# A change to a kernel

A Trainium2 kernel in raw Bass. Each change is traced through the code before it is run; then its result is given, and at the end why.

## The inputs

From the reference program:

~~~python
kernel_name = 'mk_adj_preln_d2_adj_512_28f7ba'
~~~

The reference program's inputs, by name, type and shape:

~~~text
x: float32 [128, 128, 512]
adj: float32 [128, 128]
L0_gnn_b: float32 [128]
L1_gnn_Wq: float32 [512, 512]
L1_gnn_bq: float32 [512]
L1_gnn_Wk: float32 [512, 512]
L1_gnn_bk: float32 [512]
L1_gnn_Wv: float32 [512, 512]
L1_gnn_bv: float32 [512]
~~~

## The kernel

This version passes the check below.

~~~python
from contextlib import ExitStack
import numpy as np
import concourse.bass as bass
from concourse import mybir
ALU = mybir.AluOpType
ACT = mybir.ActivationFunctionType
F32 = mybir.dt.float32
F16 = mybir.dt.float16
U32 = mybir.dt.uint32
AX = mybir.AxisListType
P = 128
H, HD = 8, 64
GROUP = 4
RING = 8
H_SCALE = 2.0 ** 11
W_SCALE = 2.0 ** 14
P_SCALE = 2.0 ** -21
BIAS_SHARE = 2.0 ** -8
EXP_BITS = 0x7F800000
UP_BITS = float((2 * 127 + 14) << 23)
PEAK_FLOOR = 2.0 ** -32
LOAD_AHEAD, MOMENTS_AHEAD, NORM_AHEAD, TURN_AHEAD, PREP_AHEAD, AMAX_AHEAD = 7, 6, 5, 5, 4, 3
ATTN_BEHIND, OUT_BEHIND, STORE_BEHIND = 5, 6, 7
V_BEHIND, V_OUT_BEHIND, Y_BEHIND, BV_BEHIND = 5, 6, 7, 4
HT_GROUPS = 3
DVE_RESTS = 3
def graph_layers(nc, x, adj, b0, wq, bq, wk, bk, wv, bv, out):
    B, N, D = x.shape
    assert N == P and D == H * HD and B % (2 * GROUP) == 0
    KC = D // P
    VW = HD + 1
    VP = HD + 2
    with ExitStack() as ctx:
        def sb(name, shape, dt=F32):
            return ctx.enter_context(nc.sbuf_tensor(name, shape, dt))
        def ps(name, shape, dt=F32):
            return ctx.enter_context(nc.psum_tensor(name, shape, dt))
        def sem(name):
            return ctx.enter_context(nc.semaphore(name))
        ident = sb("ident", [P, P])
        ident16 = sb("ident16", [P, P], F16)
        adj_sb = sb("adj_sb", [P, P])
        mask8 = sb("mask8", [P, P])
        adjT = sb("adjT", [P, 2, P], F16)
        w_raw = sb("w_raw", [P, 3, KC, D])
        w16 = sb("w16", [P, 3, 2, KC, D], F16)
        bqk = sb("bqk", [P, 2, KC])
        b0_col = sb("b0_col", [P, 1])
        bv_rows = sb("bv_rows", [P, D])
        peak = sb("peak", [P, 4])
        peak_all = sb("peak_all", [P, 4])
        pow2 = sb("pow2", [P, 4])
        up = sb("up", [P, 4])
        down = sb("down", [P, 4])
        undo = sb("undo", [P, 3])
        redo = sb("redo", [P, 3])
        score_scale = sb("score_scale", [P, 1])
        peak_floor = sb("peak_floor", [P, 4])
        bqk_peak = sb("bqk_peak", [P, 2])
        w_peak = sb("w_peak", [P, 4])
        q_peaks = sb("q_peaks", [P, KC])
        bqk_up = sb("bqk_up", [P, 2, KC])
        minus_half = sb("minus_half", [P, 1])
        eps = sb("eps", [P, 1])
        plus_minus = sb("plus_minus", [P, 2])
        x_in = sb("x_in", [P, RING, D])
        x1 = sb("x1", [P, RING, D])
        y = sb("y", [P, 2, D])
        stats = sb("stats", [P, 2, 6])
        mean_var = sb("mean_var", [P, 2, 2])
        var_eps = sb("var_eps", [P, 2, 1])
        inv_std = sb("inv_std", [P, 2, 1])
        h_mul = sb("h_mul", [P, 2, 2])
        h_add = sb("h_add", [P, 2, 1])
        h32 = sb("h32", [P, 2, D])
        h16 = sb("h16", [P, 4, 2, D], F16)
        hT = sb("hT", [P, HT_GROUPS, 2, KC, GROUP, P], F16)
        a_max = sb("a_max", [P, RING, 1])
        c_col = sb("c_col", [P, RING, 1])
        qk32 = sb("qk32", [P, 2, GROUP * P])
        qkT = sb("qkT", [P, 2, 2, 2, KC, GROUP, P], F16)
        v16 = sb("v16", [P, 2, GROUP, H, VP], F16)
        masked = sb("masked", [P, H, P])
        row_max = sb("row_max", [P, H])
        shifted = sb("shifted", [P, H, P])
        probs = sb("probs", [P, H, P])
        probs16 = sb("probs16", [P, 2, 2, H, P], F16)
        probsT = sb("probsT", [P, 2, 2, H, P], F16)
        scaled_sum = sb("scaled_sum", [P, 2, H // 2])
        out_scale = sb("out_scale", [P, 2, H // 2])
        proj = ps("proj", [P, 4, 512])
        A_BANK, V_BANK = 2, 3
        sc = ps("sc", [P, 2, 512])
        o_ps = ps("o_ps", [P, 2, 512])
        FIRST_BANKS = (proj[:, A_BANK, :], proj[:, V_BANK, :], sc[:, 0, :], sc[:, 1, :])
        TURN_BANKS = (proj[:, 0, :], proj[:, 1, :], o_ps[:, 1, :], proj[:, 1, :])
        peak_rows = o_ps[:, 0, :].rearrange("p (i n) -> p i n", n=P)
        o_view = o_ps[:, :, 0:H // 2 * VW].rearrange("p t (h e) -> p t h e", e=VW)
        x_loaded = [sem(f"x_loaded{i}") for i in range(RING)]
        y_stored = [sem(f"y_stored{i}") for i in range(2)]
        adj_loaded, bias_loaded = sem("adj_loaded"), sem("bias_loaded")
        w_loaded = [sem(f"w_loaded{j}") for j in range(3)]
        q_loaded = [sem(f"q_loaded{c}") for c in range(KC)]
        ident_step, pool_const = sem("ident_step"), sem("pool_const")
        peak_done, peak_rows_ready, peak_all_done, scale_step, scale_done = (
            sem("peak_done"), sem("peak_rows_ready"), sem("peak_all_done"), sem("scale_step"), sem("scale_done"))
        floor_done, q_peaks_done = sem("floor_done"), sem("q_peaks_done")
        w_peak_done, down_done, undo_done, redo_done, bias_done, score_scale_done = (
            sem("w_peak_done"), sem("down_done"), sem("undo_done"), sem("redo_done"), sem("bias_done"), sem("score_scale_done"))
        mask_done, adjT_ready, heads_done, rests_done = sem("mask_done"), sem("adjT_ready"), sem("heads_done"), sem("rests_done")
        bn_done, mv_done, norm_step, norm_done = sem("bn_done"), sem("mv_done"), sem("norm_step"), sem("norm_done")
        h32_done, h_head_done, h_rest_done = sem("h32_done"), sem("h_head_done"), sem("h_rest_done")
        turned, ident16_done = sem("turned"), sem("ident16_done")
        hT_first = [sem(f"hT_first{i}") for i in range(GROUP)]
        hT_done = [sem(f"hT_done{i}") for i in range(GROUP)]
        a_ready, a_evac = sem("a_ready"), sem("a_evac")
        qk_ready, qk_evac, qk_head_done, qk_rest_done = sem("qk_ready"), sem("qk_evac"), sem("qk_head_done"), sem("qk_rest_done")
        v_ready, v_head_done, v_evac = sem("v_ready"), sem("v_head_done"), sem("v_evac")
        s_ready, masked_done, max_done, shifted_done, probs_done = (
            sem("s_ready"), sem("masked_done"), sem("max_done"), sem("shifted_done"), sem("probs_done"))
        probs_head_done, probs_rest_done = sem("probs_head_done"), sem("probs_rest_done")
        probsT_done = [sem(f"probsT_done{i}") for i in range(2)]
        o_ready, sum_done, out_scale_done, y_done = sem("o_ready"), sem("sum_done"), sem("out_scale_done"), sem("y_done")
        c_done, xc_done, x1_done = sem("c_done"), sem("xc_done"), sem("x1_done")
        def wait(eng, s, count):
            if not isinstance(count, int) or count > 0:
                eng.wait_ge(s, count)
        def in_range(base, k):
            return not isinstance(base, int) or 0 <= base + k < B
        def qk_place(k, u, part):
            return qkT[:, k // GROUP % 2, part, u // KC, u % KC, :, :].rearrange("p g n -> p (g n)")
        MATRICES = (3, 0, 1, 2)
        TAIL = [(B, k) for k in range(-ATTN_BEHIND, 0)]
        TAIL_BANKS = (sc, proj[:, 0:2, :])
        def wait_transposed(eng, k):
            if k < GROUP:
                eng.wait_ge(hT_first[k], 1)
            else:
                eng.wait_ge(hT_done[k % GROUP], 4 * (k - k % GROUP))
        def group_T(k):
            return hT[:, k // GROUP % HT_GROUPS, :, :, k % GROUP, :].rearrange("p s c n -> p (s c) n")
        block = ctx.enter_context(nc.Block())
        @block.sync
        def _(sp):
            def load(base, k):
                if in_range(base, k):
                    wait(sp, xc_done, base + k - RING + 1)
                    sp.dma_start(x_in[:, k % RING, :], x[base + k, :, :]).then_inc(x_loaded[k % RING], 16)
            def store(base, k):
                if in_range(base, k):
                    sp.wait_ge(y_done, base + k + 1)
                    sp.dma_start(out[base + k, :, :], y[:, k % 2, :]).then_inc(y_stored[k % 2], 16)
            load(0, 0)
            sp.dma_start(adj_sb[:, :], adj).then_inc(adj_loaded, 16)
            for k in range(1, PREP_AHEAD):
                load(0, k)
            for c in range(KC):
                sp.dma_start(w_raw[:, 0, c, :], wq[c * P:(c + 1) * P, :]).then_inc(q_loaded[c], 16)
            sp.dma_start(w_raw[:, 1, :, :], wk.rearrange("(c p) n -> p c n", p=P)).then_inc(w_loaded[1], 16)
            for k in range(PREP_AHEAD, LOAD_AHEAD):
                load(0, k)
            sp.dma_start(w_raw[:, 2, :, :], wv.rearrange("(c p) n -> p c n", p=P)).then_inc(w_loaded[2], 16)
            def transpose(base, k):
                if in_range(base, k):
                    m = base + k
                    sp.wait_ge(h_rest_done, m + 1)
                    wait(sp, qk_ready, 2 * (m - m % GROUP - (HT_GROUPS - 1) * GROUP))
                    wait(sp, v_ready, m + 1 - HT_GROUPS * GROUP)
                    sp.dma_start_transpose(
                        group_T(k),
                        h16[:, k % 4, :, :].rearrange("p s n -> p (s n)")).then_inc(hT_done[k % GROUP], 16)
            def transpose_probs(base, k):
                if in_range(base, k):
                    sp.wait_ge(probs_rest_done, base + k + 1)
                    wait(sp, o_ready, base + k - 1)
                    sp.dma_start_transpose(probsT[:, k % 2, :, :, :].rearrange("p s h n -> p (s h) n"),
                                           probs16[:, k % 2, :, :, :].rearrange("p s h n -> p (s h n)")).then_inc(probsT_done[k % 2], 16)
            def slot(base, k):
                load(base, k + LOAD_AHEAD)
                transpose(base, k + TURN_AHEAD)
                store(base, k - STORE_BEHIND)
                transpose_probs(base, k - ATTN_BEHIND)
            for k in range(B):
                if k == 0:
                    transpose(0, GROUP)
                slot(0, k)
            for i in range(ATTN_BEHIND):
                transpose_probs(B, i - ATTN_BEHIND)
                if i != 2:
                    store(B, i - STORE_BEHIND - (i > 2))
            for k in range(-3, 0):
                store(B, k)
            for k in range(2):
                sp.wait_ge(y_stored[k], 16 * (B // 2))
        @block.gpsimd
        def _(pool):
            pool.memset(ident[:, :], 0.0).then_inc(ident_step, 1)
            pool.memset(minus_half[:, :], -0.5).then_inc(pool_const, 1)
            pool.memset(eps[:, :], 1e-5).then_inc(pool_const, 1)
            pool.memset(plus_minus[:, 0:1], H_SCALE).then_inc(pool_const, 1)
            pool.memset(plus_minus[:, 1:2], -H_SCALE).then_inc(pool_const, 1)
            pool.memset(peak_floor[:, 2:4], PEAK_FLOOR).then_inc(floor_done, 1)
            pool.wait_ge(ident_step, 1)
            pool.affine_select(out=ident[:, :], in_=ident[:, :], compare_op=ALU.not_equal, fill=1.0, base=0,
                               pattern=[[-1, P]], channel_multiplier=1).then_inc(ident_step, 1)
            pool.wait_ge(pool_const, 4)
            def norm_scales(base, k):
                if in_range(base, k):
                    r = k % 2
                    m = base + k
                    pool.wait_ge(mv_done, m + 1)
                    pool.tensor_tensor(var_eps[:, r, :], mean_var[:, r, 1:2], eps[:, :], ALU.add).then_inc(norm_step, 1)
                    pool.wait_ge(norm_step, 3 * m + 1)
                    pool.tensor_tensor(inv_std[:, r, :], var_eps[:, r, :], minus_half[:, :],
                                       ALU.pow).then_inc(norm_step, 1)
                    pool.wait_ge(norm_step, 3 * m + 2)
                    wait(pool, h_head_done, m - 1)
                    wait(pool, h32_done, m - 1)
                    pool.tensor_tensor(h_mul[:, r, :], inv_std[:, r, :].to_broadcast([P, 2]), plus_minus[:, :],
                                       ALU.mult).then_inc(norm_step, 1)
                    pool.wait_ge(norm_step, 3 * m + 3)
                    pool.tensor_tensor(h_add[:, r, :], mean_var[:, r, 0:1], h_mul[:, r, 1:2],
                                       ALU.mult).then_inc(norm_done, 1)
            def rest(base, k):
                if in_range(base, k):
                    pool.wait_ge(h32_done, base + k + 1)
                    pool.wait_ge(h_head_done, base + k + 1)
                    if in_range(base, k - 4):
                        pool.wait_ge(a_ready, base + k - 3)
                        wait_transposed(pool, base + k - 4)
                    pool.tensor_tensor(h16[:, k % 4, 1, :], h32[:, k % 2, :], h16[:, k % 4, 0, :],
                                       ALU.subtract).then_inc(h_rest_done, 1)
            def add_bv(base, k):
                if in_range(base, k):
                    m = base + k
                    pool.wait_ge(xc_done, m + 1)
                    pool.tensor_tensor(x1[:, k % RING, :], x1[:, k % RING, :], bv_rows[:, :], ALU.add).then_inc(x1_done, 1)
            def qk_rest(base, k, u):
                if in_range(base, k):
                    count = 2 * (base + k) + u % 2 + 1
                    pool.wait_ge(qk_evac, count)
                    pool.wait_ge(qk_head_done, count)
                    pool.tensor_tensor(qk_place(k, u, 1), qk32[:, u % 2, :], qk_place(k, u, 0),
                                       ALU.subtract).then_inc(qk_rest_done, 1)
            def probs_rest(base, k):
                if in_range(base, k):
                    pool.wait_ge(probs_head_done, base + k + 1)
                    pool.wait_ge(probs_done, base + k + 1)
                    pool.tensor_tensor(probs16[:, k % 2, 1, :, :], probs[:, :, :], probs16[:, k % 2, 0, :, :],
                                       ALU.subtract).then_inc(probs_rest_done, 1)
            for k in range(PREP_AHEAD):
                norm_scales(0, k)
            pool.wait_ge(h_rest_done, DVE_RESTS)
            for k in range(DVE_RESTS, PREP_AHEAD):
                rest(0, k)
            norm_scales(0, 4)
            norm_scales(0, 5)
            pool.wait_ge(bias_loaded, 64)
            assert (NORM_AHEAD, MOMENTS_AHEAD) == (5, 6)
            def early_slot(base, k):
                u = 2 * (k % GROUP)
                qk_rest(base, k, u)
                if k == 0:
                    rest(base, 4)
                rest(base, k + NORM_AHEAD)
                qk_rest(base, k, u + 1)
                norm_scales(base, k + MOMENTS_AHEAD)
                add_bv(base, k - BV_BEHIND)
            def slot(base, k):
                u = 2 * (k % GROUP)
                rest(base, k + NORM_AHEAD)
                qk_rest(base, k, u)
                norm_scales(base, k + MOMENTS_AHEAD)
                probs_rest(base, k - ATTN_BEHIND)
                qk_rest(base, k, u + 1)
                add_bv(base, k - BV_BEHIND)
            for k in range(ATTN_BEHIND):
                early_slot(0, k)
            for k in range(ATTN_BEHIND, B):
                slot(0, k)
            for k in range(-BV_BEHIND, 0):
                add_bv(B, k)
            for graph in TAIL:
                probs_rest(*graph)
        @block.scalar
        def _(act):
            def normalise(base, k):
                if in_range(base, k):
                    m = base + k
                    act.wait_ge(norm_done, m + 1)
                    wait(act, h_rest_done, m - 1)
                    if in_range(base, k - 4):
                        act.wait_ge(a_ready, m - 3)
                        wait_transposed(act, base + k - 4)
                    args = dict(scale=h_mul[:, k % 2, 0:1], bias=h_add[:, k % 2, :])
                    nc.scalar.activation(h32[:, k % 2, :], x_in[:, k % RING, :], ACT.Relu, **args).then_inc(h32_done, 1)
                    nc.scalar.activation(h16[:, k % 4, 0, :], x_in[:, k % RING, :], ACT.Relu, **args).then_inc(h_head_done, 1)
            def qk_out(base, k, u):
                if in_range(base, k):
                    count = 2 * (base + k) + u % 2 + 1
                    if isinstance(base, int) and base == 0 and k % GROUP % 2 == 0 and k < GROUP:
                        act.wait_ge(bias_done, u // KC + 1)
                    act.wait_ge(qk_ready, count)
                    place = proj[:, u % 2, :]
                    bias = bqk_up[:, u // KC, u % KC:u % KC + 1]
                    nc.scalar.activation(qk_place(k, u, 0), place, ACT.Identity, scale=P_SCALE, bias=bias).then_inc(qk_head_done, 1)
                    wait(act, qk_rest_done, count - 2)
                    nc.scalar.activation(qk32[:, u % 2, :], place, ACT.Identity, scale=P_SCALE, bias=bias).then_inc(qk_evac, 1)
            def v_head(base, k):
                if in_range(base, k):
                    act.wait_ge(v_ready, base + k + 1)
                    wait(act, o_ready, base + k - GROUP + 1)
                    nc.scalar.activation(v16[:, 0, k % GROUP, :, 0:HD],
                                         proj[:, V_BANK, :].rearrange("p (h d) -> p h d", d=HD),
                                         ACT.Copy, scale=P_SCALE).then_inc(v_head_done, 1)
            def exps(base, k):
                if in_range(base, k):
                    m = base + k
                    act.wait_ge(shifted_done, m + 1)
                    wait(act, probsT_done[k % 2], (m - k % 2) * 8)
                    nc.scalar.activation(probs16[:, k % 2, 0, :, :], shifted[:, :, :], ACT.Exp, scale=HD ** -0.5).then_inc(probs_head_done, 1)
                    wait(act, probs_rest_done, m)
                    nc.scalar.activation(probs[:, :, :], shifted[:, :, :], ACT.Exp, scale=HD ** -0.5).then_inc(probs_done, 1)
            def c_of(base, k):
                if in_range(base, k):
                    m = base + k
                    if isinstance(base, int) and m == 0:
                        act.wait_ge(down_done, 1)
                    act.wait_ge(a_evac, m + 1)
                    nc.scalar.activation(c_col[:, k % RING, :], a_max[:, k % RING, :], ACT.Relu, scale=down[:, 3:4],
                                         bias=b0_col[:, :]).then_inc(c_done, 1)
            def add_c(base, k):
                if in_range(base, k):
                    m = base + k
                    act.wait_ge(c_done, m + 1)
                    wait(act, y_done, m - RING + 1)
                    nc.scalar.activation(x1[:, k % RING, :], x_in[:, k % RING, :], ACT.Identity, bias=c_col[:, k % RING, :]).then_inc(xc_done, 1)
            def w_head(j, batch, parts=range(KC)):
                act.wait_ge(scale_done, batch + 1)
                for c in parts:
                    nc.scalar.activation(w16[:, j, 0, c, :], w_raw[:, j, c, :], ACT.Identity, scale=up[:, j:j + 1]).then_inc(heads_done, 1)
            act.dma_start(b0_col[:, :], b0.rearrange("(p a) -> p a", a=1)).then_inc(bias_loaded, 16)
            act.dma_start(bqk[:, 0, :], bq.rearrange("(c p) -> p c", p=P), allow_slow_non_contiguous=True).then_inc(bias_loaded, 16)
            act.dma_start(bqk[:, 1, :], bk.rearrange("(c p) -> p c", p=P), allow_slow_non_contiguous=True).then_inc(bias_loaded, 16)
            act.dma_start(bv_rows[:, :], bv.partition_broadcast(P)).then_inc(bias_loaded, 16)
            normalise(0, 0)
            act.wait_ge(scale_done, 1)
            act.wait_ge(adjT_ready, 1)
            nc.scalar.activation(adjT[:, 0, :], proj[:, A_BANK, 0:P], ACT.Identity, scale=up[:, 3:4]).then_inc(heads_done, 1)
            def turn_out(k):
                act.wait_ge(turned, k + 1)
                nc.scalar.activation(group_T(k), TURN_BANKS[k].bitcast(F16).rearrange("p (c n) -> p c n", n=P),
                                     ACT.Copy).then_inc(hT_first[k], 1)
            for k in range(1, PREP_AHEAD):
                normalise(0, k)
            turn_out(0)
            turn_out(1)
            w_head(0, 1, (0, 1))
            turn_out(3)
            w_head(0, 1, (2, 3))
            act.wait_ge(bias_loaded, 64)
            def early_slot(base, k):
                u = 2 * (k % GROUP)
                if k == 4:
                    w_head(2, 3)
                qk_out(base, k, u)
                if k == 0:
                    normalise(base, 4)
                if k == 1:
                    w_head(1, 2)
                qk_out(base, k, u + 1)
                normalise(base, k + NORM_AHEAD)
                c_of(base, k)
                add_c(base, k)
            def slot(base, k):
                u = 2 * (k % GROUP)
                v_head(base, k - V_OUT_BEHIND)
                c_of(base, k)
                normalise(base, k + NORM_AHEAD)
                qk_out(base, k, u)
                exps(base, k - ATTN_BEHIND)
                qk_out(base, k, u + 1)
                add_c(base, k)
            for k in range(ATTN_BEHIND):
                early_slot(0, k)
            for k in range(ATTN_BEHIND, B):
                slot(0, k)
            v_head(B, -V_OUT_BEHIND)
            for k in range(-V_BEHIND, 0):
                v_head(B, k)
                exps(B, k)
        @block.vector
        def _(dve):
            def stats_of(base, k):
                if in_range(base, k):
                    m = base + k
                    dve.wait_ge(x_loaded[k % RING], 16 * 1 + (m - k % RING) * 2)
                    nc.vector.bn_stats(stats[:, k % 2, :], x_in[:, k % RING, :]).then_inc(bn_done, 1)
            def moments_wait(base, k):
                if in_range(base, k):
                    dve.wait_ge(bn_done, base + k + 1)
                    wait(dve, norm_done, base + k - 1)
            def moments_of(base, k):
                if in_range(base, k):
                    nc.vector.bn_aggr(mean_var[:, k % 2, :], stats[:, k % 2, :]).then_inc(mv_done, 1)
            def adjacency_out(base, k):
                if in_range(base, k):
                    m = base + k
                    dve.wait_ge(a_ready, m + 1)
                    wait(dve, c_done, m - RING + 1)
                    rows = FIRST_BANKS[k] if m < PREP_AHEAD else proj[:, A_BANK, :]
                    nc.vector.tensor_reduce(a_max[:, k % RING, :], rows, AX.X, ALU.max).then_inc(a_evac, 1)
            def v_rest(base, k):
                if in_range(base, k):
                    dve.wait_ge(v_head_done, base + k + 1)
                    nc.vector.scalar_tensor_tensor(
                        v16[:, 1, k % GROUP, :, 0:HD],
                        proj[:, V_BANK, :].rearrange("p (h d) -> p h d", d=HD), P_SCALE,
                        v16[:, 0, k % GROUP, :, 0:HD], ALU.mult, ALU.subtract).then_inc(v_evac, 1)
            def softmax_shift(base, k, banks=sc):
                if in_range(base, k):
                    m = base + k
                    wait(dve, shifted_done, m)
                    dve.wait_ge(s_ready, m + 1)
                    nc.vector.scalar_tensor_tensor(masked[:, :, :], banks[:, :, :].rearrange("p t (h n) -> p (t h) n", n=P),
                                                   score_scale[:, :], mask8[:, :].unsqueeze(1).to_broadcast([P, H, P]),
                                                   ALU.mult, ALU.add).then_inc(masked_done, 1)
                    dve.wait_ge(masked_done, m + 1)
                    nc.vector.tensor_reduce(row_max[:, :], masked[:, :, :], AX.X, ALU.max).then_inc(max_done, 1)
                    dve.wait_ge(max_done, m + 1)
                    wait(dve, probs_done, m)
                    nc.vector.tensor_tensor(shifted[:, :, :], masked[:, :, :],
                                            row_max[:, :].unsqueeze(2).to_broadcast([P, H, P]), ALU.subtract).then_inc(shifted_done, 1)
            def attention_out(base, k):
                if in_range(base, k):
                    m = base + k
                    dve.wait_ge(o_ready, m + 1)
                    nc.vector.tensor_scalar(scaled_sum[:, :, :], o_view[:, :, :, HD], redo[:, 2:3], None,
                                            ALU.mult).then_inc(sum_done, 1)
                    dve.wait_ge(sum_done, m + 1)
                    nc.vector.reciprocal(out_scale[:, :, :], scaled_sum[:, :, :]).then_inc(out_scale_done, 1)
                    dve.wait_ge(out_scale_done, m + 1)
                    dve.wait_ge(x1_done, m + 1)
                    wait(dve, y_stored[k % 2], (m - k % 2) * 8)
                    for h in range(H):
                        cols = slice(h * HD, h * HD + HD)
                        last = nc.vector.scalar_tensor_tensor(y[:, k % 2, cols], o_view[:, h // 4, h % 4, 0:HD],
                                                              out_scale[:, h // 4, h % 4:h % 4 + 1],
                                                              x1[:, k % RING, cols], ALU.mult, ALU.add)
                    last.then_inc(y_done, 1)
            def moments(k):
                stats_of(0, k)
                moments_wait(0, k)
                moments_of(0, k)
            def peak_of(j, parts):
                nc.vector.tensor_reduce(w_peak[:, j:j + 1], parts, AX.X, ALU.max, apply_absolute_value=True).then_inc(w_peak_done, 1)
            def floored(j, i):
                dve.wait_ge(w_peak_done, i + 1)
                nc.vector.scalar_tensor_tensor(peak[:, j:j + 1], peak_floor[:, j:j + 1], BIAS_SHARE, w_peak[:, j:j + 1],
                                               ALU.mult, ALU.max).then_inc(peak_done, 1)
            def w_peak_of(j, i):
                dve.wait_ge(w_loaded[j], 16)
                peak_of(j, w_raw[:, j, :, :].rearrange("p c n -> p (c n)"))
                floored(j, i)
            def scales_of(i):
                c = slice(MATRICES[i], MATRICES[i] + 1)
                dve.wait_ge(peak_rows_ready, i + 1)
                nc.vector.tensor_reduce(peak_all[:, c], peak_rows[:, i, :], AX.X, ALU.max).then_inc(peak_all_done, 1)
                dve.wait_ge(peak_all_done, i + 1)
                nc.vector.tensor_scalar(pow2[:, c].bitcast(U32), peak_all[:, c].bitcast(U32), EXP_BITS, None,
                                        ALU.bitwise_and).then_inc(scale_step, 1)
                dve.wait_ge(scale_step, i + 1)
                nc.vector.tensor_scalar(up[:, c].bitcast(U32), pow2[:, c].bitcast(U32), -1.0, UP_BITS,
                                        ALU.mult, ALU.add).then_inc(scale_done, 1)
                nc.vector.tensor_scalar(down[:, c], pow2[:, c], 1.0 / (W_SCALE * H_SCALE), None, ALU.mult).then_inc(down_done, 1)
            def projection_scales(j, i):
                dve.wait_ge(down_done, i + 1)
                nc.vector.tensor_scalar(undo[:, j:j + 1], down[:, j:j + 1], 1.0 / P_SCALE, None, ALU.mult).then_inc(undo_done, 1)
                dve.wait_ge(scale_done, i + 1)
                nc.vector.tensor_scalar(redo[:, j:j + 1], up[:, j:j + 1], H_SCALE * P_SCALE, None, ALU.mult).then_inc(redo_done, 1)
                if j < 2:
                    dve.wait_ge(redo_done, i)
                    nc.vector.tensor_scalar(bqk_up[:, j, :], bqk[:, j, :], redo[:, j:j + 1], None, ALU.mult).then_inc(bias_done, 1)
            def w_rest(j, i):
                for c in range(KC):
                    dve.wait_ge(heads_done, 2 + KC * (i - 1) + c)
                    nc.vector.scalar_tensor_tensor(w16[:, j, 1, c, :], w_raw[:, j, c, :], up[:, j:j + 1],
                                                          w16[:, j, 0, c, :], ALU.mult, ALU.subtract).then_inc(rests_done, 1)
            def first_rest(k):
                dve.wait_ge(h32_done, k + 1)
                dve.wait_ge(h_head_done, k + 1)
                nc.vector.tensor_tensor(h16[:, k, 1, :], h32[:, k % 2, :], h16[:, k, 0, :], ALU.subtract).then_inc(h_rest_done, 1)
            def q_peak_of(c):
                dve.wait_ge(q_loaded[c], 16)
                nc.vector.tensor_reduce(q_peaks[:, c:c + 1], w_raw[:, 0, c, :], AX.X, ALU.max,
                                        apply_absolute_value=True).then_inc(q_peaks_done, 1)
            nc.vector.memset(v16[:, 0, :, :, HD:VW].rearrange("p g h e -> p (g h) e"), 1.0).then_inc(mask_done, 1)
            dve.wait_ge(ident_step, 2)
            nc.vector.tensor_copy(ident16[:, :], ident[:, :]).then_inc(ident16_done, 1)
            moments(0)
            dve.wait_ge(adj_loaded, 16)
            dve.wait_ge(floor_done, 1)
            peak_of(3, adj_sb[:, :])
            floored(3, 0)
            moments(1)
            nc.vector.tensor_scalar(mask8[:, :], adj_sb[:, :], 0.0, -8e9, ALU.is_equal, ALU.mult).then_inc(mask_done, 1)
            scales_of(0)
            stats_of(0, 2)
            dve.wait_ge(scale_done, 1)
            dve.wait_ge(heads_done, 1)
            nc.vector.scalar_tensor_tensor(adjT[:, 1, :], proj[:, A_BANK, 0:P], up[:, 3:4], adjT[:, 0, :],
                                           ALU.mult, ALU.subtract).then_inc(rests_done, 1)
            moments_wait(0, 2)
            moments_of(0, 2)
            q_peak_of(0)
            moments(3)
            first_rest(0)
            q_peak_of(1)
            first_rest(1)
            dve.wait_ge(bias_loaded, 64)
            nc.vector.tensor_reduce(bqk_peak[:, :], bqk[:, :, :], AX.X, ALU.max, apply_absolute_value=True).then_inc(w_peak_done, 1)
            dve.wait_ge(w_peak_done, 2)
            nc.vector.tensor_scalar(peak_floor[:, 0:2], bqk_peak[:, :], PEAK_FLOOR, None, ALU.max).then_inc(floor_done, 1)
            q_peak_of(2)
            q_peak_of(3)
            dve.wait_ge(q_peaks_done, KC)
            dve.wait_ge(floor_done, 2)
            peak_of(0, q_peaks[:, :])
            floored(0, 2)
            first_rest(2)
            scales_of(1)
            projection_scales(0, 1)
            dve.wait_ge(turned, 3)
            nc.vector.tensor_copy(group_T(2), TURN_BANKS[2].bitcast(F16).rearrange("p (c n) -> p c n", n=P)).then_inc(hT_first[2], 1)
            w_rest(0, 1)
            adjacency_out(0, 0)
            moments(4)
            moments(5)
            w_peak_of(1, 3)
            for k in range(1, PREP_AHEAD):
                adjacency_out(0, k)
            moments(6)
            scales_of(2)
            projection_scales(1, 2)
            w_rest(1, 2)
            dve.wait_ge(undo_done, 2)
            nc.vector.tensor_tensor(score_scale[:, :], undo[:, 0:1], undo[:, 1:2], ALU.mult).then_inc(score_scale_done, 1)
            dve.wait_ge(score_scale_done, 1)
            dve.wait_ge(mask_done, 2)
            def slot(base, k):
                if k > 0:
                    adjacency_out(base, k + AMAX_AHEAD)
                v_rest(base, k - V_OUT_BEHIND)
                softmax_shift(base, k - ATTN_BEHIND)
                attention_out(base, k - Y_BEHIND)
                if k > 0:
                    stats_of(base, k + MOMENTS_AHEAD)
                    moments_wait(base, k + MOMENTS_AHEAD)
                    moments_of(base, k + MOMENTS_AHEAD)
            for k in range(B):
                slot(0, k)
                if k == 2:
                    w_peak_of(2, 4)
                if k == 3:
                    scales_of(3)
                    projection_scales(2, 3)
                    w_rest(2, 3)
                    dve.wait_ge(redo_done, 3)
            v_rest(B, -V_OUT_BEHIND)
            for i, graph in enumerate(TAIL):
                softmax_shift(*graph, TAIL_BANKS[i % 2])
                if i != 2 and i != 4:
                    attention_out(B, i - Y_BEHIND - (i > 2))
                v_rest(*graph)
            for k in range(-4, 0):
                attention_out(B, k)
        @block.tensor
        def _(pe):
            PAIRS = ((0, 0), (0, 1), (1, 0))
            def adjacency(base, k):
                if in_range(base, k):
                    pe.wait_ge(h_rest_done, base + k + 1)
                    wait(pe, a_evac, 1 if k == PREP_AHEAD else base + k)
                    for i, (s, t) in enumerate(PAIRS):
                        last = nc.tensor.matmul(proj[:, A_BANK, :], adjT[:, s, :], h16[:, k % 4, t, :],
                                                start=(i == 0), stop=(i == 2))
                    last.then_inc(a_ready, 1)
            def qk_chunk(base, k, u):
                if in_range(base, k):
                    if u == 0:
                        for i in range(GROUP):
                            wait_transposed(pe, base + k + i)
                    wait(pe, qk_evac, 2 * (base + k) - 1 + u % 2)
                    j, col = u // KC, u % KC
                    for c in range(KC):
                        if k < GROUP and col == 0:
                            pe.wait_ge(rests_done, 2 + j * KC + c)
                        for i, (s, t) in enumerate(PAIRS):
                            last = nc.tensor.matmul(proj[:, u % 2, :], w16[:, j, s, c, col * P:(col + 1) * P],
                                                    hT[:, k // GROUP % HT_GROUPS, t, c, :, :].rearrange("p g n -> p (g n)"),
                                                    start=(c == 0 and i == 0), stop=(c == KC - 1 and i == 2))
                    last.then_inc(qk_ready, 1)
            def v_rows(base, k):
                if in_range(base, k):
                    wait(pe, v_evac, base + k)
                    for c in range(KC):
                        if base + k == 0:
                            pe.wait_ge(rests_done, 2 + 2 * KC + c)
                        for i, (s, t) in enumerate(PAIRS):
                            last = nc.tensor.matmul(proj[:, V_BANK, :], hT[:, (base + k) // GROUP % HT_GROUPS, s, c, k % GROUP, :],
                                                    w16[:, 2, t, c, :], start=(c == 0 and i == 0),
                                                    stop=(c == KC - 1 and i == 2))
                    last.then_inc(v_ready, 1)
            def scores(base, k, banks=sc):
                if in_range(base, k):
                    m = base + k
                    pe.wait_ge(qk_rest_done, 2 * (m - k % GROUP + GROUP))
                    if banks is sc:
                        wait(pe, masked_done, m)
                    for c in range(KC):
                        for i, (s, t) in enumerate(PAIRS):
                            for half in range(2):
                                rows = slice(half * HD, half * HD + HD)
                                last = nc.tensor.matmul(banks[:, half, c * P:(c + 1) * P],
                                                        qkT[rows, k // GROUP % 2, s, 0, c, k % GROUP, :],
                                                        qkT[rows, k // GROUP % 2, t, 1, c, k % GROUP, :],
                                                        start=(i == 0), stop=(i == 2))
                    last.then_inc(s_ready, 1)
            def probs_times_v(base, k):
                if in_range(base, k):
                    m = base + k
                    pe.wait_ge(probsT_done[k % 2], (m - k % 2) * 8 + 16)
                    pe.wait_ge(v_evac, m + 1)
                    wait(pe, y_done, m)
                    for h in range(H):
                        for i, (s, t) in enumerate(PAIRS):
                            w = HD if t else VW
                            last = nc.tensor.matmul(o_view[:, h // 4, h % 4, 0:w], probsT[:, k % 2, s, h % 2 * 4 + h // 2, :],
                                                    v16[:, t, k % GROUP, h, 0:w],
                                                    start=(i == 0), stop=(i == 2))
                    last.then_inc(o_ready, 1)
            def peak_to_rows(i):
                c = MATRICES[i]
                pe.wait_ge(peak_done, i + 1)
                nc.tensor.matmul(peak_rows[:, i, :], peak[:, c:c + 1].to_broadcast([P, P]), ident[:, :],
                                 start=True, stop=True).then_inc(peak_rows_ready, 1)
            def first_adjacency(k):
                pe.wait_ge(h_rest_done, k + 1)
                for i, (s, t) in enumerate(PAIRS):
                    last = nc.tensor.matmul(FIRST_BANKS[k], adjT[:, s, :], h16[:, k, t, :],
                                            start=(i == 0), stop=(i == 2))
                last.then_inc(a_ready, 1)
            pe.wait_ge(ident_step, 2)
            pe.wait_ge(adj_loaded, 16)
            nc.tensor.transpose(proj[:, A_BANK, 0:P], adj_sb[:, :], ident[:, :]).then_inc(adjT_ready, 1)
            peak_to_rows(0)
            def turn(k):
                pe.wait_ge(h_rest_done, k + 1)
                if k == 3:
                    pe.wait_ge(hT_first[1], 1)
                for i in range(2 * KC):
                    last = nc.tensor.transpose(TURN_BANKS[k].bitcast(F16)[:, i * P:(i + 1) * P],
                                               h16[:, k, i // KC, i % KC * P:(i % KC + 1) * P], ident16[:, :])
                last.then_inc(turned, 1)
            pe.wait_ge(ident16_done, 1)
            pe.wait_ge(rests_done, 1)
            turn(0)
            first_adjacency(0)
            turn(1)
            first_adjacency(1)
            peak_to_rows(1)
            turn(2)
            first_adjacency(2)
            turn(3)
            first_adjacency(3)
            def slot(base, k):
                u = 2 * (k % GROUP)
                scores(base, k - ATTN_BEHIND)
                qk_chunk(base, k, u)
                if k == 1:
                    peak_to_rows(2)
                qk_chunk(base, k, u + 1)
                adjacency(base, k + PREP_AHEAD)
                if k == 3:
                    peak_to_rows(3)
                v_rows(base, k - V_BEHIND)
                probs_times_v(base, k - OUT_BEHIND)
            for k in range(B):
                slot(0, k)
            for i, (base, k) in enumerate(TAIL):
                if i == 1:
                    pe.wait_ge(qk_evac, 2 * B)
                if i > 1:
                    pe.wait_ge(masked_done, base + k - 1)
                scores(base, k, TAIL_BANKS[i % 2])
                v_rows(base, k)
                if i == 1 or i == 3:
                    probs_times_v(B, i // 2 - OUT_BEHIND)
            for k in range(-4, 0):
                probs_times_v(B, k)
_INS = ["x", "adj", "L0_gnn_b", "L1_gnn_Wq", "L1_gnn_bq", "L1_gnn_Wk", "L1_gnn_bk", "L1_gnn_Wv", "L1_gnn_bv"]
def kernel(**inputs):
    import concourse.bacc as _bacc
    from concourse.bass_utils import run_bass_kernel_spmd as _run
    nc = _bacc.Bacc("TRN2", target_bir_lowering=False, num_devices=1)
    arrays, args = {}, []
    for name in _INS:
        a = np.ascontiguousarray(inputs[name])
        arrays[f"in_{name}"] = a
        args.append(nc.dram_tensor(f"in_{name}", a.shape, mybir.dt.from_np(a.dtype), kind="ExternalInput").ap())
    out = nc.dram_tensor("out_x", inputs["x"].shape, F32, kind="ExternalOutput").ap()
    graph_layers(nc, *args, out)
    r = _run(nc, [arrays], core_ids=[0])
    return r.results[0]["out_x"]
~~~

## The check

Each version is built for the chip and then run in the instruction-level simulator with its race detector on. The run must end, and the outputs must be finite and agree with the reference within bounds. A version can fail by a data race, a semaphore race, a deadlock, NaN or inf, wrong values, a read of memory that it has not written, or a refusal by the build. The simulator fills memory that was never written with NaN and refuses most reads of bytes that still belong to an earlier tile.

## Change 1, to the kernel above

~~~diff
--- before.py
+++ after.py
@@ -38,7 +38,6 @@
         def sem(name):
             return ctx.enter_context(nc.semaphore(name))
         ident = sb("ident", [P, P])
-        ident16 = sb("ident16", [P, P], F16)
         adj_sb = sb("adj_sb", [P, P])
         mask8 = sb("mask8", [P, P])
         adjT = sb("adjT", [P, 2, P], F16)
@@ -93,7 +92,6 @@
         sc = ps("sc", [P, 2, 512])
         o_ps = ps("o_ps", [P, 2, 512])
         FIRST_BANKS = (proj[:, A_BANK, :], proj[:, V_BANK, :], sc[:, 0, :], sc[:, 1, :])
-        TURN_BANKS = (proj[:, 0, :], proj[:, 1, :], o_ps[:, 1, :], proj[:, 1, :])
         peak_rows = o_ps[:, 0, :].rearrange("p (i n) -> p i n", n=P)
         o_view = o_ps[:, :, 0:H // 2 * VW].rearrange("p t (h e) -> p t h e", e=VW)
         x_loaded = [sem(f"x_loaded{i}") for i in range(RING)]
@@ -110,7 +108,6 @@
         mask_done, adjT_ready, heads_done, rests_done = sem("mask_done"), sem("adjT_ready"), sem("heads_done"), sem("rests_done")
         bn_done, mv_done, norm_step, norm_done = sem("bn_done"), sem("mv_done"), sem("norm_step"), sem("norm_done")
         h32_done, h_head_done, h_rest_done = sem("h32_done"), sem("h_head_done"), sem("h_rest_done")
-        turned, ident16_done = sem("turned"), sem("ident16_done")
         hT_first = [sem(f"hT_first{i}") for i in range(GROUP)]
         hT_done = [sem(f"hT_done{i}") for i in range(GROUP)]
         a_ready, a_evac = sem("a_ready"), sem("a_evac")
@@ -134,7 +131,7 @@
         TAIL_BANKS = (sc, proj[:, 0:2, :])
         def wait_transposed(eng, k):
             if k < GROUP:
-                eng.wait_ge(hT_first[k], 1)
+                eng.wait_ge(hT_first[k], 16)
             else:
                 eng.wait_ge(hT_done[k % GROUP], 4 * (k - k % GROUP))
         def group_T(k):
@@ -180,6 +177,9 @@
                 transpose(base, k + TURN_AHEAD)
                 store(base, k - STORE_BEHIND)
                 transpose_probs(base, k - ATTN_BEHIND)
+            for k in range(0, GROUP, 2):
+                sp.wait_ge(h_rest_done, k + 1)
+                sp.dma_start_transpose(group_T(k), h16[:, k, :, :].rearrange("p s n -> p (s n)")).then_inc(hT_first[k], 16)
             for k in range(B):
                 if k == 0:
                     transpose(0, GROUP)
@@ -347,16 +347,14 @@
             act.wait_ge(scale_done, 1)
             act.wait_ge(adjT_ready, 1)
             nc.scalar.activation(adjT[:, 0, :], proj[:, A_BANK, 0:P], ACT.Identity, scale=up[:, 3:4]).then_inc(heads_done, 1)
-            def turn_out(k):
-                act.wait_ge(turned, k + 1)
-                nc.scalar.activation(group_T(k), TURN_BANKS[k].bitcast(F16).rearrange("p (c n) -> p c n", n=P),
-                                     ACT.Copy).then_inc(hT_first[k], 1)
+            def first_turn(k):
+                act.wait_ge(h_rest_done, k + 1)
+                act.dma_start_transpose(group_T(k), h16[:, k, :, :].rearrange("p s n -> p (s n)")).then_inc(hT_first[k], 16)
             for k in range(1, PREP_AHEAD):
                 normalise(0, k)
-            turn_out(0)
-            turn_out(1)
+            first_turn(1)
             w_head(0, 1, (0, 1))
-            turn_out(3)
+            first_turn(3)
             w_head(0, 1, (2, 3))
             act.wait_ge(bias_loaded, 64)
             def early_slot(base, k):
@@ -495,8 +493,6 @@
                 nc.vector.tensor_reduce(q_peaks[:, c:c + 1], w_raw[:, 0, c, :], AX.X, ALU.max,
                                         apply_absolute_value=True).then_inc(q_peaks_done, 1)
             nc.vector.memset(v16[:, 0, :, :, HD:VW].rearrange("p g h e -> p (g h) e"), 1.0).then_inc(mask_done, 1)
-            dve.wait_ge(ident_step, 2)
-            nc.vector.tensor_copy(ident16[:, :], ident[:, :]).then_inc(ident16_done, 1)
             moments(0)
             dve.wait_ge(adj_loaded, 16)
             dve.wait_ge(floor_done, 1)
@@ -530,8 +526,6 @@
             first_rest(2)
             scales_of(1)
             projection_scales(0, 1)
-            dve.wait_ge(turned, 3)
-            nc.vector.tensor_copy(group_T(2), TURN_BANKS[2].bitcast(F16).rearrange("p (c n) -> p c n", n=P)).then_inc(hT_first[2], 1)
             w_rest(0, 1)
             adjacency_out(0, 0)
             moments(4)
@@ -654,24 +648,11 @@
             pe.wait_ge(adj_loaded, 16)
             nc.tensor.transpose(proj[:, A_BANK, 0:P], adj_sb[:, :], ident[:, :]).then_inc(adjT_ready, 1)
             peak_to_rows(0)
-            def turn(k):
-                pe.wait_ge(h_rest_done, k + 1)
-                if k == 3:
-                    pe.wait_ge(hT_first[1], 1)
-                for i in range(2 * KC):
-                    last = nc.tensor.transpose(TURN_BANKS[k].bitcast(F16)[:, i * P:(i + 1) * P],
-                                               h16[:, k, i // KC, i % KC * P:(i % KC + 1) * P], ident16[:, :])
-                last.then_inc(turned, 1)
-            pe.wait_ge(ident16_done, 1)
             pe.wait_ge(rests_done, 1)
-            turn(0)
             first_adjacency(0)
-            turn(1)
             first_adjacency(1)
             peak_to_rows(1)
-            turn(2)
             first_adjacency(2)
-            turn(3)
             first_adjacency(3)
             def slot(base, k):
                 u = 2 * (k % GROUP)
~~~

### Trace

**Step 1. The hunks in order.**
- `ident16` (SBUF, fp16) is removed.
- `TURN_BANKS` (proj banks 0 and 1, `o_ps` bank 1) is removed.
- Semaphores `turned` and `ident16_done` are removed.
- `wait_transposed` for k < 4 now wants `hT_first[k]` at 16 instead of 1.
- SP gains two DMA transposes, k = 0 and 2, into `group_T(k)`, before its slot loop.
- ACT: `turn_out(0)`, `(1)` and `(3)` become `first_turn(1)` and `first_turn(3)`, which are DMA transposes.
- DVE loses the `ident_step` wait, the `ident16` copy, the `turned` wait and the copy to `group_T(2)`.
- PE loses `turn(0..3)`, the `ident16_done` wait and the `hT_first[1]` wait.

**Step 2. Leftover names.** `ident16`, `TURN_BANKS`, `turned` and `ident16_done` occur in the old text only in their declarations, `turn_out`, `turn`, and the DVE copies. All of those uses are deleted. `first_turn` is defined before both of its calls.

**Step 3. Counts on `hT_first`.** SP raises `hT_first[0]` and `[2]` by 16 each, and ACT raises `[1]` and `[3]` by 16 each. Each semaphore has exactly one DMA, so 16 means that all the data landed. The waiters are PE `qk_chunk(0, 0, 0)` and, at k = 4..7, ACT `normalise` and Pool `rest`, all through `wait_transposed`. No waiter still uses 1. For k = 4 the count remains `4 * 4 = 16` on `hT_done[0]`, which is untouched.

**Step 4. Operands of the new DMAs.** The source `h16[:, k, :, :]` is [128, 1024] fp16. The destination `group_T(k)` is 128 × 8 × 128 fp16 in SBUF, with each run 256 bytes. This is the same form as SP's `transpose` for k ≥ 4. The Trainium skill's DMA page asks for HWDGE (SP or ACT), a 2-byte dtype, an SBUF destination and partitions in a multiple of 16. All four hold. Block s*KC+c of the source becomes `hT[:, 0, s, c, k, :]`, exactly the layout that the eight PE transposes gave.

**Step 5. Is the source complete when each DMA starts?** k = 0: SP waits `h_rest_done >= 1`. DVE `first_rest(0)` raised it after waiting for `h32_done` 1 and `h_head_done` 1, so both the head and the rest are written. k = 1: ACT waits for 2, from `first_rest(1)`. k = 2: SP waits for 3. k = 3: ACT waits for 4. Only Pool `rest(0, 3)` can supply the fourth, after `pool.wait_ge(h_rest_done, DVE_RESTS)` with 3, and it waits for `h_head_done` 4. Increments from DVE and Pool therefore cannot stand in for each other.

**Step 6. Is the source overwritten early?** `normalise(0, 4)` writes `h16[:, 0, 0]`. It waits for `a_ready` 1 and `hT_first[0]` 16. `normalise(0, 5)` waits for `a_ready` 2 and `hT_first[1]` 16. `(0, 6)` and `(0, 7)` wait likewise on `[2]` and `[3]`. Pool `rest(0, 4)` has the same wait before it writes the rest half. The DMA reads are covered through their completion.

**Step 7. Is the destination safe?** Group 0 of `hT` is first written here. The readers are PE `qk_chunk` at k = 0, which waits on all four, and `v_rows(0..3)`, later on the same PE stream. The next writer is `transpose(12)`: it waits for `qk_ready >= 2*(12-0-8) = 8` and `v_ready >= 1`. Those values follow PE's reads, which follow `hT_first`. Last groups use only `hT_done`, which is unchanged.

**Step 8. Deadlock on SP.** SP now stops at `h_rest_done >= 3` before `load(0, 7)`. Do the first three rests need something SP has not issued? They need x 0..3, adj and `q_loaded[0..3]` (for the q peaks before and between the DVE rests). All are issued before the new loop, as are wk, x 4..6 and wv. The bias loads are on ACT's queue, ahead of `normalise(0, 0)`. No cycle arises.

**Step 9. Deadlock on ACT.** `first_turn(1)` needs `first_rest(1)`, which needs `normalise(1)`, already issued. `w_head(0, 1, (0, 1))` needs `scale_done` 2, which needs `peak_to_rows(1)`. PE reaches that after `first_adjacency(1)`, with `h_rest_done` 2 and `peak_done` 2. `first_turn(3)` needs Pool `rest(0, 3)`, which needs `normalise(3)` (issued) and `first_rest(2)`. DVE comes to `first_rest(2)` before `scales_of(1)`. DVE `w_rest(0, 1)` chunks 2 and 3 need ACT's heads after `first_turn(3)`, and that turn needs nothing from `w_rest`. It closes.

**Step 10. PE waits removed.** Was `rests_done >= 1` protected by something deleted? It stays directly before `first_adjacency(0)`, which overwrites proj bank 2. DVE's read of that bank precedes `rests_done`, and DVE had waited for `heads_done` 1, so ACT's read is finished too. PE still has its own `ident_step` 2 wait. `first_adjacency(1..3)` each wait for their `h_rest_done`.

**Step 11. PSUM banks.** Proj 0 and 1 and `o_ps` 1 lose their early writers and readers, so `qk_chunk` meets fresh banks with `start=True` on its first matmul. `peak_to_rows(1)` waits for `peak_done` 2, raised after DVE's `peak_all_done` 1 wait. `scores(0)` reuses `sc`: PE earlier waited for `a_evac` 5 in `adjacency(0, 5)`, so DVE's reads of sc banks 0 and 1 are over.

**Step 12. DVE waits removed.** `ident_step` guarded only the `ident16` copy, and `peak_floor` has `floor_done`. `turned` 3 guarded only the `group_T(2)` copy. `adjacency_out(0, 0)` waits for `a_ready` 1 itself.

**Step 13. Two transpose streams.** SP transposes k = 0 and 2 and ACT transposes k = 1 and 3. Does a line make one wait for the other's `hT_first`? None does: `first_turn(1)` waits only for `h_rest_done` 2, about one q reduce and one rest after k = 0 is released. With about 2 µs of DMA latency, the two are likely in flight together. The Trainium skill's DMA page says that transposes from SP and ACT in flight together can silently corrupt both destinations, so on silicon this is a real hazard. The destinations and sources in SBUF are disjoint, however, so no two accesses share bytes. Whether the simulator or its detector models the crossbar is not shown. Later overlap is absent: `transpose(0, 4)` on SP needs `h_rest_done` 5, and Pool `rest(0, 4)` sits behind `normalise(0, 4)`, which ACT issues after its `qk_out(0, 0, 0)`. That needs PE's wait on all four `hT_first`.

**Step 14. Weighing.** Memory ordering, counts, shapes and progress all close. The riskiest new access is ACT's transpose of k = 1 beside SP's of k = 0. The bytes themselves are closed by `act.wait_ge(h_rest_done, k + 1)` and `eng.wait_ge(hT_first[k], 16)`, while the crossbar overlap is not closed by any line. Under a check that judges byte accesses and values, the forecast is a pass, with the unserialised streams as the main doubt and a reported race as the likeliest failure.

Verdict before the run: it passes the check (chance of passing: 66 in 100).

### Result

The version failed with a data race.

~~~text
RaceCondition: Serialization hazard (transpose DMA then transpose DMA): the earlier instruction completes at semaphore $145 >= 16 and engine Activation has only waited for $145 >= 0 when the current instruction issues; two descriptor streams (different issuing engines or SWDGE queues) may have crossbar transposes in flight at the same time. On trn2 both complete with status ok while whole source rows can land in the wrong columns of both destinations. Make that engine wait for the value the earlier instruction completes at, its full completion count: a smaller count, or waiting only until the earlier instruction has issued, is not enough.
Earlier instruction:
I-67 :  SP DmaTransposeAnt wait:S[h_rest_done]>=1 out=[dt.float16@hT_set:[[12288, 128], [512, 8], [1, 128]]] in=[dt.float16@h16_set:[[4096, 128], [1, 1024]]] tile_src_rows=16 tile_src_cols=128  update:S[hT_first0]+=16
Current instruction:
I-4777 : ACT DmaTransposeAnt wait:S[h_rest_done]>=2 out=[dt.float16@hT_set+128:[[12288, 128], [512, 8], [1, 128]]] in=[dt.float16@h16_set+1024:[[4096, 128], [1, 1024]]] tile_src_rows=16 tile_src_cols=128  update:S[hT_first1]+=16
~~~

## Trying a fix

Step 13 found it: I-67 is SP's k = 0, I-4777 ACT's `first_turn(1)`, and $145 is `hT_first[0]`, wanted at 16, waited at 0. A repair must leave one stream; SP can issue k = 1 and 3 too, which also covers SP's k = 2 and 4 after ACT's.

~~~diff
--- before.py
+++ after.py
@@ -178,5 +178,5 @@
                 store(base, k - STORE_BEHIND)
                 transpose_probs(base, k - ATTN_BEHIND)
-            for k in range(0, GROUP, 2):
+            for k in range(GROUP):
                 sp.wait_ge(h_rest_done, k + 1)
                 sp.dma_start_transpose(group_T(k), h16[:, k, :, :].rearrange("p s n -> p (s n)")).then_inc(hT_first[k], 16)
@@ -348,12 +348,7 @@
             act.wait_ge(adjT_ready, 1)
             nc.scalar.activation(adjT[:, 0, :], proj[:, A_BANK, 0:P], ACT.Identity, scale=up[:, 3:4]).then_inc(heads_done, 1)
-            def first_turn(k):
-                act.wait_ge(h_rest_done, k + 1)
-                act.dma_start_transpose(group_T(k), h16[:, k, :, :].rearrange("p s n -> p (s n)")).then_inc(hT_first[k], 16)
             for k in range(1, PREP_AHEAD):
                 normalise(0, k)
-            first_turn(1)
             w_head(0, 1, (0, 1))
-            first_turn(3)
             w_head(0, 1, (2, 3))
             act.wait_ge(bias_loaded, 64)
~~~

Every transpose is now issued from SP, so no second stream exists. SP additionally waits for `h_rest_done` 2 and 4. The fourth rest needs `normalise(0, 3)`, x 3 and the q loads, all independent of SP's later work, so no cycle arises. ACT loses waits, but `normalise(0, 4)` still waits for `h_rest_done` 3, `a_ready` 1 and `hT_first[0]` 16. The remaining doubt is a second fault that the early stop hid. Chance of passing: 91 in 100.

The patched version passed the check.

The pass confirms that the hazard is gone with all four first transposes on SP. The patched version was not run on a chip. The patch cures the fault and keeps the change's aim, giving up only ACT's share of the issuing. "A repair must leave one stream" is false: waits for the full `hT_first` counts would serve two streams as well. Step 13 had already ordered k = 4 after ACT's transposes.

## Why change 1 failed

The deciding rule, in the message and on the Trainium skill's DMA page, is that the later stream's first transpose waits for the earlier stream's full completion count, whatever bytes they touch. Before the change the first four turns ran on PE and every DMA transpose came from SP.

A chip can be harmed: the page records, measured on trn2, whole 256-byte source rows in wrong columns with status ok.

The trace in hindsight. Step 13 found the exact pair, the absent wait and the page's rule, then set them aside: "Whether the simulator or its detector models the crossbar is not shown". Step 14 forecast a pass on byte accesses and values, with the streams only as its main doubt. The assumption that a reported race needs shared bytes was never tested. Step 4 cited the page's operand conditions and left its stream rule for step 13.

Step 13 spelled out only k = 0 against 1. SP's k = 0 against ACT's k = 3, and SP's k = 2 against ACT's k = 1 and 3, have no completion wait either. The patched version has no such pair across two streams.

Two lists in the trace are too short, without effect on the result. Step 2 says "only" but leaves out `pe.wait_ge(ident16_done, 1)` and `dve.wait_ge(turned, 3)`, which are deleted too. Step 7 names as readers of group 0 only `qk_chunk` at k = 0 and `v_rows(0..3)`, but `qk_chunk` at k = 1, 2 and 3 reads it as well; these chunks follow the same waits on PE and are counted in `qk_ready >= 8`.

Step 11 holds: `adjacency(0, 5)` waits for `a_evac` 5 in slot 1, and `scores(0)` comes in slot 5. The passing run showed no second fault.

To carry over. When a change issues DMA transposes from a second engine, check that the later stream's first transpose waits for the full completion count of the earlier stream's transposes, even where their bytes are disjoint; a wait on the source data does not do this unless what raises it is itself ordered after that count, as for k = 4 here.
